# A change to a kernel

A Trainium2 kernel in Tile for eight cores. Each change is traced through the code before it is run; then its result is given, and at the end why.

## The inputs

From the reference program:

~~~python
kernel_name = 'mk_sandwich_d1_jaxref_r4_8dcafb'
~~~

The reference program's inputs, by name, type and shape, before any split over the cores:

~~~text
L0_attn_x: bfloat16 [2, 2048, 256]
L0_attn_norm_w: bfloat16 [256]
L0_attn_in_proj_w: bfloat16 [1024, 256]
L0_attn_conv_w: bfloat16 [512, 4]
L0_attn_conv_b: bfloat16 [512]
L0_attn_x_proj_w: bfloat16 [48, 512]
L0_attn_dt_proj_w: bfloat16 [512, 16]
L0_attn_dt_proj_b: bfloat16 [512]
L0_attn_A_log: bfloat16 [512, 16]
L0_attn_D: bfloat16 [512]
L0_attn_out_proj_w: bfloat16 [256, 512]
L0_ffn_w1_w: bfloat16 [1024, 256]
L0_ffn_w1_s: bfloat16 [1024]
L0_ffn_w2_w: bfloat16 [1024, 256]
L0_ffn_w2_s: bfloat16 [1024]
L0_ffn_h1_w: bfloat16 [1024, 1024]
L0_ffn_h1_s: bfloat16 [1024]
L0_ffn_h2_w: bfloat16 [1024, 1024]
L0_ffn_h2_s: bfloat16 [1024]
L0_ffn_w3_w: bfloat16 [256, 1024]
L0_ffn_w3_s: bfloat16 [256]
~~~

## The kernel

This version passes the check below. Lines that stand in the diff are not repeated here, as marked.

~~~python
import numpy as np
from concourse import mybir
import concourse.bass as bass
F = mybir.dt.float32
B = mybir.dt.bfloat16
AF = mybir.ActivationFunctionType
OP = mybir.AluOpType
G = [list(range(8))]
ALL = ("core_a", "core_b", "hbm")
NCH = 4
W = 64
CT = 8 * W
def input_shard_spec():
    return {
        "L0_attn_A_log": (("core_b", "hbm"), None),
        "L0_ffn_w1_w": (ALL, None),
        "L0_ffn_w1_s": (ALL,),
        "L0_ffn_w2_w": (ALL, None),
        "L0_ffn_w2_s": (ALL,),
        "L0_ffn_h1_w": (ALL, None),
        "L0_ffn_h1_s": (ALL,),
        "L0_ffn_h2_w": (ALL, None),
        "L0_ffn_h2_s": (ALL,),
        "L0_ffn_w3_w": (None, ALL),
    }
def kernel(tc, ins, outs):
    nc = tc.nc
    ins = {k: v[tuple(slice(None) for _ in v.shape)] for k, v in ins.items()}
    x = ins["L0_attn_x"]
    out = outs[0]
    pid = nc.partition_id()
    bat = pid // 4
    prev = (pid + 7) % 8
    bc_dram = [nc.dram_tensor("bc_dram0", [32, 2, 8, W], B), nc.dram_tensor("bc_dram1", [32, 6, 8, W], B)]
    from contextlib import ExitStack
    with ExitStack() as st:
        cst = st.enter_context(tc.sbuf_pool(name="cst", bufs=1))
        psY = st.enter_context(tc.psum_pool(name="psY", bufs=2))
        psF = st.enter_context(tc.psum_pool(name="psF", bufs=2))
        psS = st.enter_context(tc.psum_pool(name="psS", bufs=1))
        psB = st.enter_context(tc.psum_pool(name="psB", bufs=1))
        sc = st.enter_context(tc.sbuf_pool(name="sc", bufs=3))
        st.enter_context(tc.manual_schedule())
        ff = st.enter_context(tc.sbuf_pool(name="ff", bufs=2))
        pre_cm = tc.sbuf_pool(name="pre", bufs=1)
        pre = pre_cm.__enter__()
        def ps1():
            return psB.tile([128, 512], F, name="sb")
        def ps1p():
            return psS.tile([128, 512], F, name="s1")
        def ps2():
            return psF.tile([128, 2, 512], F, name="f2")
        ident = cst.tile([128, 128], B, name="ident")
        nc.gpsimd.memset(ident[:], 1.0)
        nc.gpsimd.affine_select(out=ident[:], in_=ident[:], compare_op=OP.is_equal, fill=0.0, base=0,
# ... lines 56 to 61 stand in the diff
        xh = pre.tile([6, 256], B, name="xh")
        xh2 = pre.tile([18, 256], B, name="xh2")
        wn = pre.tile([128, 8, 256], B, name="wn")
        cw = pre.tile([128, 4, 4], B, name="cw")
        def load_x(eng, b, c0, c1):
            xb = x[b].rearrange("(c r i) e -> i c r e", c=NCH, r=8)
            eng.dma_start(out=xt[b * W:(b + 1) * W, c0:c1, :].unsqueeze(2), in_=xb[:, c0:c1, bass.ds(pid, 1), :])
        def load_halo(eng, b, c):
            off = prev * W + (W - 3) if c == 0 else pid * W + (c * CT - 3)
# ... lines 71 to 82 stand in the diff
        mdr = nc.inline_tensor(mtab, name="mtab")
        nc.scalar.dma_start(out=msk[:], in_=mdr[bass.ds(pid, 1), :, :].rearrange("a p o -> (a p) o"))
        rows = pre.tile([6, 128], B, name="rows")
        nc.scalar.dma_start(out=rows[4:6, :], in_=ins["L0_attn_norm_w"].rearrange("(o p) -> o p", p=128))
        nc.scalar.dma_start(out=rows[0:4, :], in_=ins["L0_attn_D"].rearrange("(o p) -> o p", p=128))
        cb_row = pre.tile([1, 512], B, name="cb_row")
        nc.scalar.dma_start(out=cb_row[:], in_=ins["L0_attn_conv_b"].unsqueeze(0))
        xpn = pre.tile([48, 512], B, name="xpn")
        nc.sync.dma_start(out=xpn[:], in_=ins["L0_attn_x_proj_w"])
        dwn = pre.tile([128, 4, 16], B, name="dwn")
        nc.sync.dma_start(out=dwn[:], in_=ins["L0_attn_dt_proj_w"].rearrange("(o p) r -> p o r", p=128))
        db_row = pre.tile([1, 512], B, name="db_row")
        nc.sync.dma_start(out=db_row[:], in_=ins["L0_attn_dt_proj_b"].unsqueeze(0))
        al = pre.tile([128, 16], B, name="al")
        nc.sync.dma_start(out=al[:], in_=ins["L0_attn_A_log"])
        for b in range(2):
            load_x(nc.sync, b, 1, 4)
        for c in range(1, NCH):
            for b in range(2):
                load_halo(nc.sync, b, c)
        nc.sync.dma_start(out=wn[:, 4:8, :], in_=ins["L0_attn_in_proj_w"][512:1024, :].rearrange("(o p) i -> p o i", p=128))
        opn = pre.tile([128, 2, 512], B, name="opn")
        nc.sync.dma_start(out=opn[:], in_=ins["L0_attn_out_proj_w"].rearrange("(o p) d -> p o d", p=128))
        fs = pre.tile([6, 128], B, name="fs")
        for k, nm in enumerate(("w1_s", "w2_s", "h1_s", "h2_s")):
            nc.sync.dma_start(out=fs[k:k + 1, :], in_=ins["L0_ffn_" + nm].unsqueeze(0))
        nc.sync.dma_start(out=fs[4:6, :], in_=ins["L0_ffn_w3_s"].rearrange("(o p) -> o p", p=128))
        fw = pre.tile([128, 2, 256], B, name="fw")
        nc.sync.dma_start(out=fw[:, 0, :], in_=ins["L0_ffn_w1_w"])
        nc.sync.dma_start(out=fw[:, 1, :], in_=ins["L0_ffn_w2_w"])
        fh = pre.tile([128, 2, 1024], B, name="fh")
        nc.sync.dma_start(out=fh[:, 0, :], in_=ins["L0_ffn_h1_w"])
        nc.sync.dma_start(out=fh[:, 1, :], in_=ins["L0_ffn_h2_w"])
        f3 = pre.tile([128, 2, 128], B, name="f3")
        nc.sync.dma_start(out=f3[:], in_=ins["L0_ffn_w3_w"].rearrange("(o p) i -> p o i", p=128))
        A = cst.tile([128, 16], F, name="A")
        EPS1 = 1e-5
# ... lines 120 to 147 stand in the diff
        r1 = cst.tile([128, 5], F, name="r1")
        xn = cst.tile([128, NCH, 256], B, name="xn")
        def stats(src, np_, col):
            s6 = ff.tile([128, 6], F, name="s6")
            nc.vector.bn_stats(out=s6[:np_, :], in_=src)
            nc.vector.bn_aggr(out=mv[:np_, col, :], in_=s6[:np_, :])
        rr = pre.tile([128, 5], F, name="rr")
        rt = pre.tile([128, 5], F, name="rt")
        def rms_rstd(c0, c1):
            nc.vector.tensor_scalar(out=rt[:, c0:c1], in0=mv[:, c0:c1, 1], scalar1=1.0 + EPS2, scalar2=EPS1 * EPS2,
                                    op0=OP.mult, op1=OP.add)
            nc.gpsimd.tensor_tensor(out=rr[:, c0:c1], in0=rt[:, c0:c1], in1=mhalf[:, c0:c1], op=OP.pow)
        def normed(src, np_, col):
            h = ff.tile([128, 256], B, name="hb")
            nc.vector.tensor_scalar(out=h[:np_, :], in0=src, scalar1=mv[:np_, col, 0:1], scalar2=rr[:np_, col:col + 1],
                                    op0=OP.subtract, op1=OP.mult)
            return h
        def tok_T(c, h):
            p = ps1()
# ... lines 167 to 172 stand in the diff
        def halo_T(h, np_, c0, c1):
            p = ps1()
            pb = p[:].bitcast(B)
# ... lines 176 to 203 stand in the diff
                for o in range(2):
                    nc.tensor.matmul(p[:, o, :], lhsT=wn[:, q * 2 + o, kk * 128:(kk + 1) * 128],
                                     rhs=dg[:, q * 2 + o, :, :].rearrange("p a b -> p (a b)"), start=True, stop=True)
                if kk == 0:
                    nc.scalar.activation(out=wu[:, kk, q * 2:q * 2 + 2, :], in_=p[:], func=AF.Copy,
                                         scale=cols[:, 4 + kk:5 + kk])
                else:
# ... lines 211 to 218 stand in the diff
        for o in range(4):
            nc.tensor.transpose(pb[:, o * 48:(o + 1) * 48], xpn[:, o * 128:(o + 1) * 128], ident[0:48, 0:48])
        nc.scalar.copy(out=xpT[:].rearrange("p a b -> p (a b)"), in_=pb[:, 0:192])
        dwT = pre.tile([16, 4, 128], B, name="dwT")
        p = ps1()
        pb = p[:].bitcast(B)
        for o in range(4):
            nc.tensor.transpose(pb[0:16, o * 128:(o + 1) * 128], dwn[:, o, :], ident[:])
        nc.scalar.copy(out=dwT[:].rearrange("p a b -> p (a b)"), in_=pb[0:16, 0:512])
        uc = cst.tile([128, 4, NCH, 128], B, name="uc")
        sz = cst.tile([128, 4, NCH, 128], B, name="sz")
        def hview(kk, c0, c1, t):
            return hT[:, kk, c0:c1, :, t:t + W].rearrange("p c b t -> p (c b) t")
        def conv_mm(dst, o, c0, c1):
            n = 0
            for kk in range(2):
                for t in range(4):
                    nc.tensor.matmul(dst, lhsT=wu[:, kk, o, t * 128:(t + 1) * 128], rhs=hview(kk, c0, c1, t),
                                     start=(n == 0), stop=False)
                    n += 1
            w = (c1 - c0) * 128
            nc.tensor.matmul(dst, lhsT=cb_row[:, o * 128:(o + 1) * 128], rhs=ones[:, :w], start=False, stop=True)
        def dt_mm(dst, o, xdt, w):
            nc.tensor.matmul(dst, lhsT=dwT[:, o, :], rhs=xdt[:, :w], start=True, stop=False)
            nc.tensor.matmul(dst, lhsT=db_row[:, o * 128:(o + 1) * 128], rhs=ones[:, :w], start=False, stop=True)
        rA = [cst.tile([128, 8, 2, 1, W], B, name="rA0"), cst.tile([128, 8, 2, 3, W], B, name="rA1")]
        sA = [pre.tile([128, 8, 2, 1, W], B, name="sA0"), pre.tile([128, 8, 2, 3, W], B, name="sA1")]
        xbc = [cst.tile([32, 128], B, name="xbc0"), cst.tile([32, 384], B, name="xbc1")]
# ... lines 247 to 272 stand in the diff
            for o in range(4):
                nc.tensor.matmul(pd[0:16, :w], lhsT=xpT[:, o, 0:16],
                                 rhs=uc[:, o, c0:c1, :].rearrange("p c n -> p (c n)"), start=(o == 0), stop=(o == 3))
# ... lines 276 to 287 stand in the diff
                    nc.scalar.activation(out=ov, in_=v[:, o - o0, :].rearrange("p (c b i) -> p c b i", b=2, i=W),
                                         func=AF.Softplus)
# ... lines 290 to 296 stand in the diff
        opT = cst.tile([128, 4, 256], B, name="opT")
        ucd = cst.tile([128, 4, NCH, 128], B, name="ucd")
        def z_part():
            for kk in range(2):
                p = ps1()
# ... lines 302 to 319 stand in the diff
            for d in range(4):
# ... lines 321 to 337 stand in the diff
        wA = []
        def ffn_weights():
            fsc = cst.tile([128, 6], F, name="fsc")
# ... lines 341 to 347 stand in the diff
                nc.vector.tensor_scalar(out=fd[:, k, :], in0=ident[:], scalar1=fsc[:, k:k + 1], scalar2=None,
                                        op0=OP.mult)
            srcs = [(fw[:, 0, 0:128], 0), (fw[:, 0, 128:256], 0), (fw[:, 1, 0:128], 1), (fw[:, 1, 128:256], 1)]
            srcs += [(fh[:, 0, k * 128:(k + 1) * 128], 2) for k in range(8)]
            srcs += [(fh[:, 1, k * 128:(k + 1) * 128], 3) for k in range(8)]
            srcs += [(f3[:, 0, :], 4), (f3[:, 1, :], 5)]
            for g in range(0, 22, 4):
                p = ps1()
                m = min(4, 22 - g)
# ... lines 357 to 363 stand in the diff
            late = st.enter_context(tc.sbuf_pool(name="late", bufs=1))
            for i, (lo, hi) in enumerate(((0, 4), (4, 12), (12, 20), (20, 22))):
                t = late.tile([128, 8, hi - lo, 128], B, name="wA%d" % i)
# ... lines 367 to 374 stand in the diff
        yps = [None] * NCH
        NG = NCH * 4
        bbt, cbt, dbt, hst = {}, {}, {}, {}
        dat, hct = {}, {}
        def loc(c):
            return (0, 0) if c == 0 else (1, c - 1)
        def load_bc(s):
            if s >= NG:
                return
            c, g = divmod(s, 4)
            part, k = loc(c)
            for d, q, nm in ((bbt, 0, "bb"), (cbt, 1, "cb")):
                t = sc.tile([128, 4, CT], B, name=nm)
                src = bc_dram[part][q * 16 + g * 4:q * 16 + g * 4 + 4, bass.ds(bat + 2 * k, 1), :, :]
                nc.sync.dma_start(out=t[:], in_=src.rearrange("n s r i -> n (s r i)").unsqueeze(0)
                                  .to_broadcast([128, 4, CT]))
                d[s] = t
        def rview(c, q):
            part, k = loc(c)
            return rA[part][:, :, q, k, :]
        def emit_exp(q):
# ... lines 396 to 402 stand in the diff
            return s % 5 == 2
        def emit_db(s, k):
            if s >= NG:
                return
            c, g = divmod(s, 4)
            if k == 0:
                dbt[s] = sc.tile([128, 4, 8, W], B, name="db", bufs=2)
            bv = bbt[s][:].rearrange("p n (r i) -> p n r i", r=8)
            if on_pool(s):
                nc.gpsimd.tensor_tensor(out=dbt[s][:, k, :, :], in0=bv[:, k, :, :], in1=rview(c, 1), op=OP.mult)
            elif k == 1:
                nc.vector.tensor_tensor(out=dbt[s][:], in0=bv,
                                        in1=rview(c, 1).unsqueeze(1).to_broadcast([128, 4, 8, W]), op=OP.mult)
        def emit_scan(q):
            s, k = divmod(q, 4)
            c, g = divmod(s, 4)
            n = g * 4 + k
            if k == 0:
                hst[s] = sc.tile([128, 4, CT], B, name="hs", bufs=2)
            nc.vector.tensor_tensor_scan(
                out=hst[s][:, k, :], data0=dat.pop(q)[:].rearrange("p r i -> p (r i)"),
                data1=dbt[s][:, k, :, :].rearrange("p r i -> p (r i)"),
                initial=state[:, n:n + 1], op0=OP.mult, op1=OP.add)
        def emit_hc(q):
            s, k = divmod(q, 4)
            c, g = divmod(s, 4)
            t = sc.tile([128, CT], B, name="hc", bufs=6)
            nc.gpsimd.tensor_tensor(out=t[:], in0=hst[s][:, k, :], in1=cbt[s][:, k, :], op=OP.mult)
            hct[q] = t
            if k == 3 and c < NCH - 1:
                nc.gpsimd.tensor_copy(out=state[:, g * 4:g * 4 + 4], in_=hst[s][:, :, CT - 1])
        def emit_ysum(q):
            if q < 0:
                return
            c, n = divmod(q, 16)
            if n == 0:
# ... lines 439 to 445 stand in the diff
            nc.vector.bn_stats(out=s6[:], in_=src)
            nc.vector.bn_aggr(out=m[:], in_=s6[:])
            e = ff.tile([128, 1], F, name="e1")
# ... lines 449 to 467 stand in the diff
                                    in1=sz[:, :, c, :].rearrange("p o (b i) -> p b o i", b=2), op=OP.mult)
            po = ps1p()
            nc.tensor.matmul(po[:, :256], lhsT=ident[:], rhs=xn[:, c, :], start=True, stop=False)
            for o in range(4):
                nc.tensor.matmul(po[:, :256], lhsT=ucd[:, o, c, :], rhs=opT[:, o, :], start=False, stop=False)
# ... lines 473 to 479 stand in the diff
                                           op0=OP.mult, op1=OP.add)
            k1 = ff.tile([128, 1], F, name="k1")
            nc.vector.tensor_tensor(out=k1[:], in0=m1[:, 0:1], in1=ra[:], op=OP.mult)
            m, r = yield from rstd(x1[:])
            hb = ff.tile([128, 256], B, name="hb")
            nc.vector.tensor_scalar(out=hb[:], in0=x1[:], scalar1=m[:, 0:1], scalar2=r[:], op0=OP.subtract, op1=OP.mult)
            pt_ = ps1p()
# ... lines 487 to 540 stand in the diff
                    out=out[b, c * CT:(c + 1) * CT, :].rearrange("(r i) e -> i r e", r=8),
                    in_=og[b * W:(b + 1) * W, :, :])
# ... lines 543 to 557 stand in the diff
            ready["pre"] = True
            yield from z_part()
# ... lines 560 to 596 stand in the diff
~~~

## The check

Each version is built for the chip and then run in the instruction-level simulator with its race detector on. The run must end, and the outputs must be finite and agree with the reference within bounds. A version can fail by a data race, a semaphore race, a deadlock, NaN or inf, wrong values, a read of memory that it has not written, or a refusal by the build. The simulator fills memory that was never written with NaN and refuses most reads of bytes that still belong to an earlier tile. Tile gives a tile its slot at its first write; tiles of one tag take their slots in the order in which the code first writes them, while other ready work may be reordered; a deadlock over slots is found when the kernel is built.

## Change 1, to the kernel above

~~~diff
--- before.py
+++ after.py
@@ -56,6 +56,8 @@
                                 pattern=[[-1, 128]], channel_multiplier=1)
         mhalf = cst.tile([128, 8], F, name="mhalf")
         nc.gpsimd.memset(mhalf[:], -0.5)
+        wsrc = pre.tile([128, 512], B, name="wsrc")
+        nc.vector.memset(wsrc[:], 0.0)
         ones = cst.tile([1, 512], B, name="ones")
         nc.vector.memset(ones[:], 1.0)
         xt = cst.tile([128, NCH, 256], B, name="xt")
@@ -71,12 +73,17 @@
             s = c * 2 + b if c == 0 else c * 2 + b - 2
             t = xh if c == 0 else xh2
             eng.dma_start(out=t[3 * s:3 * s + 3, :], in_=x[b, bass.ds(off, 3), :])
+        nc.gpsimd.dma_start(out=cw[:], in_=ins["L0_attn_conv_w"].rearrange("(o p) k -> p o k", p=128))
         load_x(nc.sync, 0, 0, 1)
         load_x(nc.scalar, 1, 0, 1)
-        nc.scalar.dma_start(out=cw[:], in_=ins["L0_attn_conv_w"].rearrange("(o p) k -> p o k", p=128))
-        load_halo(nc.sync, 0, 0)
+        nc.sync.dma_start(out=wn[:, 0:4, :], in_=ins["L0_attn_in_proj_w"][0:512, :].rearrange("(o p) i -> p o i", p=128))
+        load_halo(nc.scalar, 0, 0)
         load_halo(nc.scalar, 1, 0)
-        nc.sync.dma_start(out=wn[:, 0:4, :], in_=ins["L0_attn_in_proj_w"][0:512, :].rearrange("(o p) i -> p o i", p=128))
+        act0 = pre.tile([1, 8], B, name="act0")
+        nc.scalar.activation(out=act0[:], in_=ones[:, 0:8], func=AF.Silu)
+        for k in range(12):
+            p = ps2()
+            nc.tensor.matmul(p[:, 0, :], lhsT=ident[:], rhs=wsrc[:], start=True, stop=True)
         msk = pre.tile([6, 1], F, name="msk")
         mtab = np.ones((8, 6, 1), np.float32)
         mtab[0, 0:6] = 0.0
@@ -120,28 +127,33 @@
         EPS2 = 1.1920928955078125e-07
         bg = []
         busy = [False]
-        def tick():
-            for it in list(bg):
-                try:
-                    next(it)
-                except StopIteration:
-                    bg.remove(it)
+        now = [0.0]
+        def spawn(it, front=False):
+            bg.insert(0 if front else len(bg), [it, now[0]])
+        def tick(dt):
+            now[0] += dt
+            for e in list(bg):
+                while e[1] <= now[0]:
+                    try:
+                        e[1] = max(e[1], now[0] - 0.7) + next(e[0])
+                    except StopIteration:
+                        bg.remove(e)
+                        break
         def drain(it):
             for _ in it:
                 pass
-        def exchange(dst, src, stream, **kw):
+        def exchange(dst, src, stream, lat=3.5, **kw):
             while busy[0]:
-                yield
+                yield 0.5
             busy[0] = True
             cm = tc.collective(replica_groups=G, shared_outs=[dst], sems=1, stream=stream)
             cc = cm.__enter__()
             n = cc.remote_dma_broadcast_einops(dst, src, remote_sem=cc.sems[0], **kw)
-            for _ in range(EXW[0]):
-                yield
+            yield lat
             cc.wait_inc(cc.sems[0], n, acquire=[dst])
             cm.__exit__(None, None, None)
             busy[0] = False
-        EXW = [0]
+        ready = {}
         mv = pre.tile([128, 5, 2], F, name="mv")
         nc.gpsimd.memset(mv[:], 1.0)
         hT = pre.tile([128, 2, NCH, 2, W + 3], B, name="hT")
@@ -167,6 +179,7 @@
             pb = p[:].bitcast(B)
             for kk in range(2):
                 nc.tensor.transpose(pb[:, kk * 128:(kk + 1) * 128], h[:, kk * 128:(kk + 1) * 128], ident[:])
+            yield 1.5
             nc.vector.tensor_copy(
                 out=hT[:, :, c, :, 3:],
                 in_=pb[:, 0:256].rearrange("p (k b i) -> p k b i", k=2, b=2))
@@ -176,28 +189,31 @@
             for kk in range(2):
                 nc.tensor.transpose(pb[:, kk * np_:(kk + 1) * np_], h[:np_, kk * 128:(kk + 1) * 128],
                                     ident[0:np_, 0:np_])
+            yield 1.5
             nc.vector.tensor_copy(out=hT[:, :, c0:c1, :, 0:3].rearrange("p k c b t -> p k (c b) t"),
                                   in_=pb[:, 0:2 * np_].rearrange("p (k s t) -> p k s t", k=2, t=3))
         cols = cst.tile([128, 6], F, name="cols")
         dg = pre.tile([128, 4, 4, 128], B, name="dg")
-        def mk_dg(o):
-            nc.vector.tensor_tensor(
+        def mk_dg(o, eng):
+            eng.tensor_tensor(
                 out=dg[:, o, :, :], in0=ident[:].unsqueeze(1).to_broadcast([128, 4, 128]),
                 in1=cw[:, o, :].unsqueeze(2).to_broadcast([128, 4, 128]), op=OP.mult)
         wu = pre.tile([128, 2, 4, 512], B, name="wu")
         wz = pre.tile([128, 2, 512], B, name="wz")
-        for o in range(4):
-            mk_dg(o)
+        mk_dg(2, nc.gpsimd)
+        stats(xt[:, 0, :], 128, 1)
+        stats(xh[:, :], 6, 0)
+        mk_dg(0, nc.vector)
+        rms_rstd(0, 2)
+        mk_dg(1, nc.vector)
+        mk_dg(3, nc.gpsimd)
+        nc.vector.tensor_tensor(out=rr[0:6, 0:1], in0=rr[0:6, 0:1], in1=msk[:, :], op=OP.mult)
+        h0 = normed(xt[:, 0, :], 128, 1)
+        hh0 = normed(xh[:, :], 6, 0)
         p = ps1()
         pb = p[:].bitcast(B)
         nc.tensor.transpose(pb[:, 0:6], rows[:, :], ident[0:6, 0:6])
         nc.vector.tensor_copy(out=cols[:], in_=pb[:, 0:6])
-        stats(xt[:, 0, :], 128, 1)
-        stats(xh[:, :], 6, 0)
-        rms_rstd(0, 2)
-        nc.vector.tensor_tensor(out=rr[0:6, 0:1], in0=rr[0:6, 0:1], in1=msk[:, :], op=OP.mult)
-        h0 = normed(xt[:, 0, :], 128, 1)
-        hh0 = normed(xh[:, :], 6, 0)
         for q in range(2):
             for kk in range(2):
                 p = ps2()
@@ -211,8 +227,8 @@
                     nc.vector.tensor_scalar(out=wu[:, kk, q * 2:q * 2 + 2, :], in0=p[:], scalar1=cols[:, 4 + kk:5 + kk],
                                             scalar2=None, op0=OP.mult)
             if q == 0:
-                tok_T(0, h0)
-                halo_T(hh0, 6, 0, 1)
+                drain(tok_T(0, h0))
+                drain(halo_T(hh0, 6, 0, 1))
         xpT = pre.tile([128, 4, 48], B, name="xpT")
         p = ps1()
         pb = p[:].bitcast(B)
@@ -247,26 +263,25 @@
         def pre_main(part):
             c0, c1 = (0, 1) if part == 0 else (1, 4)
             w = (c1 - c0) * 128
-            def run(mm, fin):
+            def run(mm, fin, cost):
                 if part == 0:
                     p = ps1()
                     v = p[:].rearrange("p (o n) -> p o n", o=4)
                     for o in range(4):
                         mm(v[:, o, :], o)
-                    yield
                     fin(v, 0, 4)
                 else:
+                    ps = [ps2(), ps2()]
+                    for o in range(4):
+                        mm(ps[o // 2][:, o % 2, :w], o)
+                        yield cost
+                    yield 0.7
                     for q in range(2):
-                        p = ps2()
-                        for o in range(2):
-                            mm(p[:, o, :w], q * 2 + o)
-                            yield
-                        yield
-                        fin(p[:, :, :w], q * 2, q * 2 + 2)
+                        fin(ps[q][:, :, :w], q * 2, q * 2 + 2)
             yield from run(lambda d, o: conv_mm(d, o, c0, c1),
                            lambda v, o0, o1: nc.scalar.activation(
-                               out=uc[:, o0:o1, c0:c1, :].rearrange("p o c n -> p o (c n)"), in_=v, func=AF.Silu))
-            yield
+                               out=uc[:, o0:o1, c0:c1, :].rearrange("p o c n -> p o (c n)"), in_=v, func=AF.Silu), 2.0)
+            yield 3.0
             xdt = pre.tile([16, w], B, name="xdt%d" % part)
             p = ps2()
             pd, pc = p[:, 0, :], p[:, 1, :]
@@ -276,12 +291,14 @@
             for o in range(4):
                 nc.tensor.matmul(pc[0:32, :w], lhsT=xpT[:, o, 16:48],
                                  rhs=uc[:, o, c0:c1, :].rearrange("p c n -> p (c n)"), start=(o == 0), stop=(o == 3))
-            yield
+            yield 2.5
             nc.vector.tensor_copy(out=xdt[:], in_=pd[0:16, :w])
             nc.vector.tensor_copy(out=xbc[part][:], in_=pc[0:32, :w])
             sv = sA[part][:].rearrange("p (b o) q c i -> p q o c b i", b=2)
+            yield 0.7
             yield from exchange(bc_dram[part][:], xbc[part][:].rearrange("p (s i) -> p s i", i=W), "bc",
                                 repeat="R n s i -> S n s R i")
+            ready["bc%d" % part] = True
             def fin_dt(v, o0, o1):
                 for o in range(o0, o1):
                     ov = sv[:, 0, o, :, :, :]
@@ -290,7 +307,8 @@
                     (nc.vector if part == 0 else nc.gpsimd).tensor_tensor(
                         out=sv[:, 1, o, :, :, :], in0=ov,
                         in1=uc[:, o, c0:c1, :].rearrange("p c (b i) -> p c b i", b=2), op=OP.mult)
-            yield from run(lambda d, o: dt_mm(d, o, xdt, w), fin_dt)
+            yield from run(lambda d, o: dt_mm(d, o, xdt, w), fin_dt, 0.7)
+            yield 4.0 if part else 0
             yield from exchange(rA[part][:].rearrange("p r q c i -> p r (q c i)"),
                                 sA[part][:].rearrange("p r q c i -> p r (q c i)"), "a2a",
                                 rearrange="R p S f -> S p R f")
@@ -302,18 +320,20 @@
                 for o in range(4):
                     nc.tensor.matmul(p[:, o * 128:(o + 1) * 128], lhsT=wn[:, 4 + o, kk * 128:(kk + 1) * 128],
                                      rhs=ident[:], start=True, stop=True)
-                yield
+                yield 1.2
                 nc.scalar.activation(out=wz[:, kk, :], in_=p[:], func=AF.Copy, scale=cols[:, 4 + kk:5 + kk])
+            ps = [ps2(), ps2()]
             for q in range(2):
-                yield
-                p = ps2()
+                yield 1.4
                 for o in range(2):
                     for kk in range(2):
-                        nc.tensor.matmul(p[:, o, :], lhsT=wz[:, kk, (q * 2 + o) * 128:(q * 2 + o + 1) * 128],
+                        nc.tensor.matmul(ps[q][:, o, :], lhsT=wz[:, kk, (q * 2 + o) * 128:(q * 2 + o + 1) * 128],
                                          rhs=hview(kk, 0, 4, 3), start=(kk == 0), stop=(kk == 1))
-                yield
-                nc.scalar.activation(out=sz[:, q * 2:q * 2 + 2, :, :].rearrange("p o c n -> p o (c n)"), in_=p[:],
+            yield 2.0
+            for q in range(2):
+                nc.scalar.activation(out=sz[:, q * 2:q * 2 + 2, :, :].rearrange("p o c n -> p o (c n)"), in_=ps[q][:],
                                      func=AF.Silu)
+            yield 3.5
         def misc():
             p = ps1()
             pb = p[:].bitcast(B)
@@ -321,17 +341,17 @@
                 for o in range(2):
                     nc.tensor.transpose(pb[:, d * 256 + o * 128: d * 256 + (o + 1) * 128],
                                         opn[:, o, d * 128:(d + 1) * 128], ident[:])
-            yield
+            yield 1.4
             nc.scalar.copy(out=opT[:].rearrange("p a b -> p (a b)"), in_=pb[:, :])
             t = pre.tile([128, 4], F, name="t4")
             nc.vector.tensor_scalar(out=t[:], in0=mv[:, 1:5, 1], scalar1=EPS1, scalar2=None, op0=OP.add)
             nc.gpsimd.tensor_tensor(out=r1[:, 0:4], in0=t[:], in1=mhalf[:, 0:4], op=OP.pow)
             for o in range(4):
-                yield
+                yield 1.4
                 nc.vector.scalar_tensor_tensor(out=ucd[:, o, :, :], in0=uc[:, o, :, :], scalar=cols[:, o:o + 1],
                                                in1=sz[:, o, :, :], op0=OP.mult, op1=OP.mult)
             for c in range(NCH):
-                yield
+                yield 1.4
                 nc.vector.tensor_scalar(out=xn[:, c, :], in0=xt[:, c, :], scalar1=mv[:, c + 1, 0:1],
                                         scalar2=r1[:, c:c + 1], op0=OP.subtract, op1=OP.mult)
         fT = cst.tile([128, 22, 128], B, name="fT")
@@ -341,7 +361,7 @@
             p = ps1()
             pb = p[:].bitcast(B)
             nc.tensor.transpose(pb[:, 0:6], fs[:, :], ident[0:6, 0:6])
-            yield
+            yield 1.4
             nc.vector.tensor_copy(out=fsc[:], in_=pb[:, 0:6])
             fd = pre.tile([128, 6, 128], B, name="fd")
             for k in range(6):
@@ -357,7 +377,7 @@
                 for k in range(m):
                     s, d = srcs[g + k]
                     nc.tensor.matmul(p[:, k * 128:(k + 1) * 128], lhsT=s, rhs=fd[:, d, :], start=True, stop=True)
-                yield
+                yield 1.4
                 nc.scalar.copy(out=fT[:, g:g + m, :].rearrange("p a b -> p (a b)"), in_=p[:, 0:m * 128])
         def ffn_gather():
             pre_cm.__exit__(None, None, None)
@@ -367,8 +387,9 @@
                 wA.append(t)
             for i, (lo, hi) in enumerate(((0, 4), (4, 12), (12, 20), (20, 22))):
                 yield from exchange(wA[i][:].rearrange("p r a b -> p r (a b)"),
-                                    fT[:, lo:hi, :].rearrange("p a b -> p (a b)"), "w", repeat="R p f -> S p R f")
-                yield
+                                    fT[:, lo:hi, :].rearrange("p a b -> p (a b)"), "w", repeat="R p f -> S p R f",
+                                    lat=8.0 if hi - lo == 8 else 3.5)
+                ready["w%d" % i] = True
         state = cst.tile([128, 16], F, name="state")
         nc.gpsimd.memset(state[:], 0.0)
         yr = [None] * NCH
@@ -396,7 +417,7 @@
             if q >= NG * 4:
                 return
             c, n = divmod(q, 16)
-            t = sc.tile([128, 8, W], F, name="da", bufs=8)
+            t = sc.tile([128, 8, W], F, name="da", bufs=14)
             nc.scalar.activation(out=t[:], in_=rview(c, 0), func=AF.Exp, scale=A[:, n:n + 1])
             dat[q] = t
         def on_pool(s):
@@ -439,7 +460,7 @@
                 yps[c] = psY.tile([128, CT], F, name="yps")
             nc.tensor.matmul(yps[c][:], lhsT=ident[:], rhs=hct.pop(q)[:], start=(n == 0), stop=(n == 15))
             if n == 15:
-                bg.insert(0, post(c))
+                spawn(post(c), front=True)
         def rstd(src):
             s6 = ff.tile([128, 6], F, name="s6")
             m = ff.tile([128, 2], F, name="m2")
@@ -449,19 +470,19 @@
             nc.vector.tensor_scalar(out=e[:], in0=m[:, 1:2], scalar1=EPS1, scalar2=None, op0=OP.add)
             r = ff.tile([128, 1], F, name="rs")
             nc.gpsimd.tensor_tensor(out=r[:], in0=e[:], in1=mhalf[:, 0:1], op=OP.pow)
-            yield
-            yield
+            yield 2.1
             return m, r
         def post(c):
+            yield 1.4
             ys = ff.tile([128, 8, W], B, name="ys")
             nc.scalar.copy(out=ys[:].rearrange("p r i -> p (r i)"), in_=yps[c][:])
-            yield
+            yield 1.0
             yrt = ff.tile([128, 8, W], B, name="yr")
             yield from exchange(yrt[:], ys[:], "y", rearrange="R p S f -> S p R f")
-            yield
-            while ready.get("post"):
-                yield
-            ready["post"] = True
+            yield 0.3
+            while ready.get("half1"):
+                yield 0.7
+            ready["half1"] = True
             g = ff.tile([128, 4, 2, W], B, name="g")
             nc.vector.tensor_tensor(out=g[:].rearrange("p o b i -> p b o i"),
                                     in0=yrt[:].rearrange("p (b o) i -> p b o i", b=2),
@@ -473,7 +494,7 @@
             for o in range(4):
                 nc.tensor.matmul(po[:, :256], lhsT=g[:, o, :, :].rearrange("p b i -> p (b i)"), rhs=opT[:, o, :],
                                  start=False, stop=(o == 3))
-            yield
+            yield 2.5
             m1, ra = yield from rstd(po[:, :256])
             x1 = ff.tile([128, 256], F, name="x1")
             nc.vector.scalar_tensor_tensor(out=x1[:], in0=po[:, :256], scalar=ra[:], in1=xt[:, c, :],
@@ -487,54 +508,59 @@
             pb_ = pt_[:].bitcast(B)
             for kk in range(2):
                 nc.tensor.transpose(pb_[:, kk * 128:(kk + 1) * 128], hb[:, kk * 128:(kk + 1) * 128], ident[:])
-            yield
+            yield 1.5
             hbT = ff.tile([128, 2, 128], B, name="hbT")
             nc.vector.tensor_copy(out=hbT[:].rearrange("p a b -> p (a b)"), in_=pb_[:, 0:256])
-            while "w" not in ready:
-                yield
+            ready["half1"] = False
+            while ready.get("half2") or "w0" not in ready:
+                yield 0.7
+            ready["half2"] = True
             w12, wh1, wh2, w3 = wA
             p1 = psF.tile([128, 8, 128], F, name="f2")
             p2 = psF.tile([128, 8, 128], F, name="f2")
-            for o in range(8):
-                for kk in range(2):
-                    nc.tensor.matmul(p1[:, o, :], lhsT=w12[:, o, kk, :], rhs=hbT[:, kk, :], start=(kk == 0), stop=(kk == 1))
-            yield
-            for o in range(8):
-                for kk in range(2):
-                    nc.tensor.matmul(p2[:, o, :], lhsT=w12[:, o, 2 + kk, :], rhs=hbT[:, kk, :], start=(kk == 0), stop=(kk == 1))
+            for h, pp in ((0, p1), (2, p2)):
+                for o in range(8):
+                    for kk in range(2):
+                        nc.tensor.matmul(pp[:, o, :], lhsT=w12[:, o, h + kk, :], rhs=hbT[:, kk, :], start=(kk == 0),
+                                         stop=(kk == 1))
+                yield 1.4
             a1 = ff.tile([128, 8, 128], B, name="a1")
             nc.scalar.activation(out=a1[:], in_=p1[:], func=AF.Silu)
-            yield
-            yield
+            yield 3.0
             nc.vector.tensor_tensor(out=a1[:], in0=a1[:], in1=p2[:], op=OP.mult)
             prev_a = a1
-            for wgt in (wh1, wh2):
+            yield 1.4
+            for wi, wgt in ((1, wh1), (2, wh2)):
+                while "w%d" % wi not in ready:
+                    yield 0.7
                 ph = psF.tile([128, 8, 128], F, name="f2")
                 for o in range(8):
                     for kk in range(8):
                         nc.tensor.matmul(ph[:, o, :], lhsT=wgt[:, o, kk, :], rhs=prev_a[:, kk, :],
                                          start=(kk == 0), stop=(kk == 7))
-                    if o in (2, 5):
-                        yield
-                yield
+                    yield 0.7
+                yield 0.7
                 a2 = ff.tile([128, 8, 128], B, name="a2")
                 nc.scalar.activation(out=a2[:], in_=ph[:], func=AF.Gelu)
                 prev_a = a2
-                yield
-            pq = ps1p()
+                yield 2.5
+            while "w3" not in ready:
+                yield 0.7
+            pq = ps1()
             for kk in range(8):
                 nc.tensor.matmul(pq[:, :256], lhsT=prev_a[:, kk, :], rhs=w3[:, kk, :, :].rearrange("p a b -> p (a b)"),
                                  start=(kk == 0), stop=(kk == 7))
-            yield
+            ready["half2"] = False
+            yield 2.0
             m, r = yield from rstd(pq[:, :256])
             k2 = ff.tile([128, 1], F, name="k2")
             nc.vector.scalar_tensor_tensor(out=k2[:], in0=m[:, 0:1], scalar=r[:], in1=k1[:], op0=OP.mult, op1=OP.add)
             f = ff.tile([128, 256], F, name="fo")
             nc.vector.scalar_tensor_tensor(out=f[:], in0=pq[:, :256], scalar=r[:], in1=x1[:], op0=OP.mult, op1=OP.add)
-            ready["post"] = False
             ob = ff.tile([128, 256], B, name="ob")
             nc.vector.tensor_scalar(out=ob[:], in0=f[:], scalar1=k2[:], scalar2=None, op0=OP.subtract)
             og = ff.tile([128, 8, 256], B, name="og")
+            yield 0.7
             yield from exchange(og[:], ob[:], "o", repeat="R p f -> S p R f")
             for b in range(2):
                 nc.sync.dma_start(
@@ -543,15 +569,13 @@
         def rest_norms():
             for c in range(1, NCH):
                 stats(xt[:, c, :], 128, c + 1)
-                yield
+                yield 0.7
             stats(xh2[:, :], 18, 0)
             rms_rstd(0, 5)
-            yield
-            yield
+            yield 2.0
             for c in range(1, NCH):
-                tok_T(c, normed(xt[:, c, :], 128, c + 1))
-                yield
-            halo_T(normed(xh2[:, :], 18, 0), 18, 1, 4)
+                yield from tok_T(c, normed(xt[:, c, :], 128, c + 1))
+            yield from halo_T(normed(xh2[:, :], 18, 0), 18, 1, 4)
         def background():
             yield from rest_norms()
             yield from pre_main(1)
@@ -560,37 +584,41 @@
             yield from misc()
             yield from ffn_weights()
             yield from ffn_gather()
-            ready["w"] = True
-        ready = {}
         drain(pre_main(0))
         nc.scalar.activation(out=A[:], in_=al[:], func=AF.Exp)
         nc.vector.tensor_scalar(out=A[:], in0=A[:], scalar1=-1.0, scalar2=None, op0=OP.mult)
-        EXW[0] = 2
-        bg.append(background())
+        spawn(background())
         LAG = 3
-        load_bc(0)
-        load_bc(1)
-        for q in range(4):
-            emit_exp(q)
-            emit_db(0, q)
+        AHEAD = 10
+        nl = ne = 0
+        def need(key):
+            while key not in ready:
+                tick(0.7)
         for q in range(NG * 4):
             s, k = divmod(q, 4)
-            if k == 0:
-                load_bc(s + 2)
-            emit_exp(q + 4)
+            while nl <= min(s + 2, NG - 1) and (nl < 4 or "bc1" in ready or nl <= s + 1):
+                if nl >= 4:
+                    need("bc1")
+                load_bc(nl)
+                nl += 1
+            if q == 0:
+                for i in range(4):
+                    emit_exp(i)
+                    emit_db(0, i)
+                ne = 4
+            if q >= 12:
+                need("pre")
+            for i in range(2):
+                if ne < min(q + AHEAD, NG * 4) and (ne < 16 or "pre" in ready):
+                    emit_exp(ne)
+                    ne += 1
+            tick(0.7)
             emit_scan(q)
             emit_hc(q)
             emit_db(s + 1, k)
             emit_ysum(q - LAG)
-            tick()
-            tick()
-            if q < 10:
-                tick()
-            elif q == 10:
-                while "pre" not in ready:
-                    tick()
+            tick(0.7)
         for q in range(NG * 4 - LAG, NG * 4):
             emit_ysum(q)
-        EXW[0] = 0
         while bg:
-            tick()
+            tick(0.7)
~~~

### Trace

1. Hunks in order.
   - `wsrc` (pre, 1024 B) and its memset are added.
   - The `cw` load moves to the gpsimd queue, `wn[:, 0:4]` moves earlier, and the halo load moves to scalar.
   - `act0` and twelve warm-up matmuls into `ps2()` (tag f2) are added.
   - `tick(dt)` becomes a virtual clock; `spawn` and `lat` replace EXW.
   - `tok_T` and `halo_T` become generators.
   - `mk_dg` takes an engine, and stats and norms are reordered.
   - `pre_main`, `z_part`, `misc`, `ffn_weights` and `ffn_gather` yield durations; two f2 tiles are held together.
   - `ready` gains bc1 and w0..w3.
   - da goes from 8 to 14 slots.
   - `post` splits its lock into half1 and half2, and pq moves from tag s1 to tag sb.
   - The main loop gets AHEAD, `need`, `nl` and `ne`.

2. Warm-up. `nc.tensor.matmul(p[:, 0, :], lhsT=ident[:], rhs=wsrc[:], ...)`: ident comes from the earlier memset and affine_select, wsrc from `nc.vector.memset(wsrc[:], 0.0)`. Output is 512 fp32, one bank. The tiles have no reader, so each slot frees after its own matmul. `act0` reads `ones`, set above it. Closed by those writes.

3. Space. da grows by 6 × 2048 = 12288 B. Roughly: cst 34.8 KB, sc 75.8 KB, ff 30 KB, pre about 47 KB, or 184 KiB in all. The Trainium skill's SBUF page gives about 208 KiB usable. The late pool, 22 × 2048 = 45056 B, comes after pre closes. It fits.

4. Does da run out? `ne < min(q + AHEAD, NG * 4)` allows tiles q..q+9 live when `emit_scan(q)` pops q: 10 of 14. bb and cb: `nl <= s + 2` gives s, s+1, s+2, three slots, and the readers of s-1 are all issued by then. Both hold.

5. Is bc_dram1 read before it is written? At s=2, nl=4 fails `nl <= s + 1` unless bc1 is ready. At q=12 (s=3) it passes, and `need("bc1")` ticks until the exchange ends. Then `if q >= 12: need("pre")` covers rA1 before `emit_db(4, ...)`, and `ne < 16 or "pre" in ready` covers the exps. Closed.

6. PSUM slots. `run` and `z_part` each hold two f2 tiles, and both precede ffn_gather in one generator, while post takes f2 only after `"w0" not in ready` ends. pq takes sb only after w3, when the background has finished. These do not collide.

7. post consumes what misc makes: `rhs=xn[:, c, :]`, `lhsT=ucd[:, o, c, :]`, `rhs=opT[:, o, :]`. Does anything make post wait for misc? Before those matmuls its only waits are `yield 1.4`, `yield 1.0`, the exchange, `yield 0.3` and `while ready.get("half1")`. No key for misc exists in `ready`. So order is set by the virtual clock alone and must be computed.

8. Background clock from 0.
   - rest_norms: 3 × 0.7 = 2.1, +2.0 = 4.1, three tok_T × 1.5 = 8.6, halo 1.5 = 10.1.
   - pre_main(1): 4 × 2.0 = 18.1, +0.7 = 18.8, +3.0 = 21.8, +2.5 = 24.3, +0.7 = 25.0, exchange 3.5 = 28.5 (bc1). Then 4 × 0.7 = 31.3, +0.7 = 32.0, +4.0 = 36.0, exchange 3.5 = 39.5, where pre is set.
   - z_part: 1.2 twice = 41.9, 1.4 twice = 44.7, +2.0 = 46.7 (sz written), +3.5 = 50.2.
   - misc: opT at 51.6; ucd o=0..3 at 53.0, 54.4, 55.8, 57.2; xn c=0..3 at 58.6, 60.0, 61.4, 62.8.

   `e[1] = max(e[1], now[0] - 0.7) + next(e[0])` keeps these times exact with 0.7 ticks, since no wake is more than one tick late.

9. Main loop clock. q=0..11 use 24 ticks, to 16.8. At q=12, `need` runs to the first tick at or after 39.5, which is tick 57, at 39.9. Then there are two ticks per q: the first tick of q=12 is 40.6, and that of q=18 is 40.6 + 6 × 1.4 = 49.0. There `emit_ysum(15)` has n=15 and calls `spawn(post(0), front=True)` with wake time 49.0.

10. post(0): `yield 1.4` → 50.4, ys copy; `yield 1.0` → 51.4. Is the exchange busy? The a2a ended at 39.5 and the first w exchange only begins after ffn_weights, at 72.6, so it is free. lat 3.5 → 54.9; `yield 0.3` → 55.2. half1 is unset. At tick 79 (55.3) post emits g and then `nc.tensor.matmul(po[:, :256], lhsT=ident[:], rhs=xn[:, c, :], start=True, stop=False)` with c=0, followed by the four ucd matmuls.

11. At tick 79 the background has reached 54.4: opT, ucd[0] and ucd[1] are written. ucd[2] comes at tick 80, ucd[3] at tick 82 (57.2 → 57.4), and xn[:, 0] at tick 84 (58.6 → 58.8). So the matmul on xn is issued five ticks before the only write to xn in the program. Rounding of 0.7 sums moves this by one tick at most, which cannot hide a gap of 3.4.

12. Could scheduling put the write first? `tc.manual_schedule()` is in force, and in any case a read preceding the write in the traced order has no RAW edge to it; the later write only gets a WAR edge. xn is a bufs=1 cst tile whose first write has not occurred, so the read meets a tile with no slot or bytes never filled. ucd[:, 2] and ucd[:, 3] fall the same way.

13. Was this order safe before? Old code drained to pre by q=10, gave at least two ticks per q, and ran one step per tick: z_part 6 and misc 9, 15 ticks in all. post(0) was spawned at least 14 ticks later and then took several more before its xn matmul. So the lengthened z_part and misc durations, together with the later pre drain, create the fault.

14. Remaining places. x1 and k1 (two slots) may have a third live post, since half1 frees before half2 does; that would be met much later, after post(2) spawns at 93.8, so it does not come first. `dg` on gpsimd touches SBUF only. `rms_rstd(0, 2)` follows both stats calls.

15. Weighing: the read of `xn[:, 0, :]` and of `ucd[:, 2:4, 0, :]` before any write is fixed by program order on every schedule, and it is the earliest fault found. The forecast is a read of never-written memory, reported by the build or by the simulator; NaN from those bytes is the second possibility, and the x1 slot deadlock a later one.

Verdict before the run: it reads memory that it has not written, or goes out of bounds (chance of passing: 4 in 100).

### Result

The version deadlocked.

~~~text
concourse.bass_interp.DeadlockException: Deadlock detected!
Tile x1_1599 (needed by I-1600, InstTensorScalarPtr from kernel.py::500) is waiting for a slot of tag 'x1' (without tag= or offset=, a tile's tag is its name) of pool 'ff' (bufs=2); all of that tag's slots are held by x1_1360, x1_1485.
If the tiles on a line above must be live at the same time, raise bufs= for their tag or give some of them another tag.
Core 0, ins I-1602, InstTensorTensor from kernel.py::503 deadlocked waiting for instruction I-1600, InstTensorScalarPtr from kernel.py::500 to start in instruction I-1602
Core 0, ins I-1605, InstBNStats from kernel.py::467 deadlocked waiting for instruction I-1600, InstTensorScalarPtr from kernel.py::500 to complete in instruction I-1605
Core 0, ins I-1605, InstBNStats from kernel.py::467 deadlocked waiting for instruction I-1602, InstTensorTensor from kernel.py::503 to start in instruction I-1605
Core 0, ins I-1606, InstBNStatsAggregate from kernel.py::468 deadlocked waiting for instruction I-1605, InstBNStats from kernel.py::467 to complete in instruction I-1606
Core 0, ins I-1608, InstTensorScalarPtr from kernel.py::470 deadlocked waiting for instruction I-1606, InstBNStatsAggregate from kernel.py::468 to complete in instruction I-1608
Core 0, ins I-1610, InstTensorTensor from kernel.py::472 deadlocked waiting for instruction I-1608, InstTensorScalarPtr from kernel.py::470 to complete in instruction I-1610
Core 0, ins I-1629, InstTensorScalarPtr from kernel.py::506 deadlocked waiting for instruction I-1610, InstTensorTensor from kernel.py::472 to complete in instruction I-1629
Core 0, ins I-1629, InstTensorScalarPtr from kernel.py::506 deadlocked waiting for instruction I-1600, InstTensorScalarPtr from kernel.py::500 to complete in instruction I-1629
Core 0, ins I-1629, InstTensorScalarPtr from kernel.py::506 deadlocked waiting for instruction I-1606, InstBNStatsAggregate from kernel.py::468 to complete in instruction I-1629
[cut]
~~~

## Trying a fix

Step 14 found it: `x1_1599` at line 500 needs a third `x1` slot while `x1_1360` and `x1_1485` hold both. `k1` lives as long. Four slots give each of the `NCH` posts its own. Step 11's `xn` and `ucd` fault needs a `misc` key. The message is cut.

~~~diff
--- before.py
+++ after.py
@@ -481,5 +481,5 @@
             yield from exchange(yrt[:], ys[:], "y", rearrange="R p S f -> S p R f")
             yield 0.3
-            while ready.get("half1"):
+            while ready.get("half1") or "misc" not in ready:
                 yield 0.7
             ready["half1"] = True
@@ -497,8 +497,8 @@
             yield 2.5
             m1, ra = yield from rstd(po[:, :256])
-            x1 = ff.tile([128, 256], F, name="x1")
+            x1 = ff.tile([128, 256], F, name="x1", bufs=4)
             nc.vector.scalar_tensor_tensor(out=x1[:], in0=po[:, :256], scalar=ra[:], in1=xt[:, c, :],
                                            op0=OP.mult, op1=OP.add)
-            k1 = ff.tile([128, 1], F, name="k1")
+            k1 = ff.tile([128, 1], F, name="k1", bufs=4)
             nc.vector.tensor_tensor(out=k1[:], in0=m1[:, 0:1], in1=ra[:], op=OP.mult)
             m, r = yield from rstd(x1[:])
@@ -583,4 +583,5 @@
             yield from z_part()
             yield from misc()
+            ready["misc"] = True
             yield from ffn_weights()
             yield from ffn_gather()
~~~

Four posts write four `x1` and four `k1` tiles, so neither tag can run out. The space grows by about 2 KB per partition, within step 3's margin. The `misc` key holds post(0) until about 62.8; the background waits on no post's half, so the key is always set. `hbT` keeps two slots: by the clock post(1) has read its tile before post(3) writes. A fault hidden behind the deadlock is the remaining risk. Chance of passing: 77 in 100.

The patched version passed the check.

The run confirms that the four edits together pass; none ran alone, and the patched version was not run on a chip. The patch cures the slot fault. The `misc` key orders `post(0)`'s reads behind their writes, and gives up post(0)'s start at 55.3, before `misc` ends. That fault rests on the recount, as no run showed it. `hbT` also outlives `half1` on two slots. The try names the wrong post there: by the clock it is `post(2)` that has read its tile before `post(3)` writes near 127, while `post(1)` still waits for `half2`. `bufs=4` there would free it from the clock.

## Why change 1 failed

The rule comes from the message and the code: when all slots of its tag are held, a write that needs a new slot waits for the last use of some tile of its tag, so that use must not itself wait for the write, be it by standing behind it on an engine whose order `tc.manual_schedule()` fixes, as here, or through a chain of waits. An `x1` lives until `nc.vector.scalar_tensor_tensor(out=f[:], in0=pq[:, :256], scalar=r[:], in1=x1[:], ...)`, near the end of `post`. The old lock, `ready["post"]`, ran from before `g` until after that read, so one `x1` lived at a time. Change 1 clears `ready["half1"]` right after `hbT`.

By the virtual clock the likely holders are `post(1)` and `post(2)`, and the blocked one is `post(3)`. The four `w` exchanges follow each other without a yield and hold `busy` from 72.6 to about 95.6, so `post(1)` is held up. `post(2)` stands before it in `bg` and takes the free exchange first, then `half1`, and later `half2`, from about 108 to 133. `post(1)` writes its `x1` near 113 and waits for `half2`. `post(3)` reaches its `x1` near 123, before either holder's last read is traced.

The second rule, from the recount: a read must be traced after the write that fills its bytes, and virtual durations do not secure that. A key set after the writer does.

On a chip. The build stops while the instructions are being ordered, so no program exists and nothing reaches a chip.

The trace in hindsight. Step 14 saw the place, "a third live post, since half1 frees before half2 does", but set it aside: "it does not come first". Step 15 then ranked the faults by virtual time. A slot deadlock is found when the kernel is built, so a later clock time did not make it later. The trace never followed the tile to its reader; the removed `ready["post"] = False` below `f` showed the lost protection.

The second fault, `xn` and `ucd` read by `post(0)` near 55.3 before `misc` writes `xn` near 58.6, recounts correctly. No run showed it, as the build stopped at the deadlock. The patched version does not have it: `"misc" not in ready` holds `post`, and `ready["misc"] = True` follows `misc()`.

To carry over. When a change ends a lock earlier, list each tile that outlives the new release, and count how many can be live against `bufs` before the oldest one's last reader is issued. Rank a slot deadlock by when it is checked, at build, ahead of a fault that only the simulator would see.
